# A change to a kernel

A Trainium2 kernel in raw Bass. Each change is traced through the code before it is run; then its result is given, and at the end why.

## The inputs

The reference program's inputs, by name, type and shape:

~~~text
x: float32 [4, 512, 512]
ctx_1024: float32 [4, 512, 256]
L0_attn_wq: float32 [512, 512]
L0_attn_wk: float32 [64, 512]
L0_attn_wv: float32 [64, 512]
L0_attn_wo: float32 [512, 512]
L0_attn_bq: float32 [512]
L0_attn_bk: float32 [64]
L0_attn_bv: float32 [64]
L0_xattn_in_proj_w: float32 [512, 256]
L0_xattn_conv_w: float32 [512, 1, 4]
L0_xattn_conv_b: float32 [512]
L0_xattn_x_proj_w: float32 [48, 512]
L0_xattn_dt_proj_w: float32 [512, 16]
L0_xattn_dt_proj_b: float32 [512]
L0_xattn_A_log: float32 [512, 16]
L0_xattn_D: float32 [512]
L0_ffn_Wg: float32 [1408, 512]
L0_ffn_Wu: float32 [1408, 512]
L0_ffn_Wd: float32 [512, 1408]
L0_ffn_Wr: float32 [8, 512]
L0_ffn_Ag: float32 [8, 16, 512]
L0_ffn_Bg: float32 [8, 1408, 16]
L0_ffn_Au: float32 [8, 16, 512]
L0_ffn_Bu: float32 [8, 1408, 16]
L0_ffn_Ad: float32 [8, 16, 1408]
L0_ffn_Bd: float32 [8, 512, 16]
~~~

## The kernel

This version passes the check below. Parts that the changes do not touch are left out, as marked.

~~~python
from contextlib import ExitStack
import concourse.bass as bass
from concourse import mybir
F32 = mybir.dt.float32
BF16 = mybir.dt.bfloat16
ALU = mybir.AluOpType
ACT = mybir.ActivationFunctionType
AX = mybir.AxisListType
P = 128
BATCH, L, D = 4, 512, 512
HEADS, KV_HEADS, HD = 16, 2, 32
NT = L // P
KT = D // P
MT = HEADS * HD // P
HPT = P // HD
# ... lines 16 to 18 left out
JT = DI // P
NS = 16
RANK = 16
TAPS = 4
DFF = 1408
FT = DFF // P
NE, LR = 8, 16
EPS = 1e-5
SCALE = HD ** -0.5
# ... lines 28 to 36 stand in the diff
def log1p_coefficients(degree):
    import numpy as np
# ... lines 39 to 47 left out
EVALS = len(EVAL)
STEPS = MT * NT * 2
TILES = MT + 1
DOWN = EVALS
ATT = DOWN + FT
SLOTS = ATT + STEPS
NORM_SLOTS = [EVAL_AT[FT - 2 - NT + i, 2] for i in range(NT)]
# ... lines 55 to 64 stand in the diff
    assert used > free
    return min(free + 1, used)
def plan(counts):
    pieces = [("poly", k) for k in range(NPOLY + 2)]
    for n in range(NS):
        pieces += [("mul", n), ("run", n), ("out", n)]
    assert sum(counts) == len(pieces), (sum(counts), len(pieces))
    slots, at, k = [{"dve": [], "bc": [], "decay": [], "add": []} for _ in range(SLOTS)], {}, 0
    for s, count in enumerate(counts):
        for piece in pieces[k:k + count]:
            slots[s]["dve"].append(piece)
            at[piece] = s
        k += count
    for n in range(NS):
        slots[between(at["poly", NPOLY - 4] if n < 2 else at["out", n - 2], at["mul", n])]["bc"].append(n)
        slots[between(at["poly", NPOLY + 1] if n < 2 else at["run", n - 2], at["run", n])]["decay"].append(n)
        slots[at["out", n]]["add"].append(n)
    return slots
def spread_over(total, places):
# ... lines 84 to 117 stand in the diff
        names += [("xin", j) for j in range(JT)] + [("dt", j) for j in range(JT)]
# ... lines 119 to 124 stand in the diff
        names += [("xt2", i) for i in range(NT)] + [("mask", k) for k in range(4)] + [("lowg", 0), ("lowu", 0)]
        if not last:
            for e in range(EVALS):
                names += dt_uses(e)
            names += [("xt", i) for i in range(NT)]
    if not last:
        for f in range(FT):
            if f == 0 and first:
# ... lines 133 to 143 stand in the diff
def decoder_layer(nc, x, ctx_t, wq, wk, wv, wo, w_in, w_x, w_dt, w_lora, w_r, b_down, a_down, w_tiles, w_adapt, w_down,
                  vectors, constants, out, bc_rows):
    with ExitStack() as stack:
        def sb(name, shape, dt=F32):
            return stack.enter_context(nc.sbuf_tensor(name, shape, dt))
        def ps(name, shape):
            return stack.enter_context(nc.psum_tensor(name, shape, F32))
        def sem(name):
            return stack.enter_context(nc.semaphore(name))
# ... lines 153 to 159 left out
        lora_sb = sb("lora_sb", [P, 2, KT, P])
        wr_sb = sb("wr_sb", [P, KT, NE])
        bd_sb = sb("bd_sb", [P, D])
        ad_sb = sb("ad_sb", [P, FT, P])
        vec = sb("vec", [P, V_COLS])
# ... lines 165 to 170 stand in the diff
        rot = cst[:, C_ROT:C_ROT + P]
        cos_t, sin_t = cst[:, C_COS:C_COS + L], cst[:, C_SIN:C_SIN + L]
        xa = sb("xa", [P, NT, D])
# ... lines 174 to 187 stand in the diff
        w_sb = sb("w_sb", [P, 2, WBASE])
        wb_sb = sb("wb_sb", [P, 2, WADAPT])
        wd_sb = sb("wd_sb", [P, 2, D])
        ctx_sb = xn_att[:, 0:CT, :]
        dt_sb = sb("dt_sb", [P, JT, L])
# ... lines 193 to 200 left out
        scrap = sb("scrap", [1, 1])
        scrap_a = sb("scrap_a", [1, 1])
        stats = sb("stats", [P, NT, 6])
# ... lines 204 to 220 stand in the diff
        wd_loaded = [sem(f"wd_loaded{k}") for k in range(2)]
        stored = sem("stored")
        consts_ready = sem("consts_ready")
        conv_halved = sem("conv_halved")
        work_full = [sem("work_full0"), sem("work_full1")]
        work_free = [sem("work_free0"), sem("work_free1")]
        norm_chain = {k: sem("norm_chain_" + k) for k in ("att", "z", "ffn")}
        rstd_ready = {k: sem("rstd_ready_" + k) for k in ("att", "z", "ffn")}
        xn_ready = {k: sem("xn_ready_" + k) for k in ("att", "z", "ffn")}
        xt_ready = {k: sem("xt_ready_" + k) for k in ("att", "ffn")}
# ... lines 231 to 234 left out
        v_moved = sem("v_moved")
        v_turned = sem("v_turned")
# ... lines 237 to 248 stand in the diff
        gated_ready = sem("gated_ready")
        x2_ready = sem("x2_ready")
# ... lines 251 to 264 left out
        scan_chain = sem("scan_chain")
# ... lines 266 to 282 left out
        x3_ready = sem("x3_ready")
# ... lines 284 to 292 left out
            def end(self):
                assert self.n == self.per, (self.semaphore, self.n, self.per)
# ... lines 295 to 301 stand in the diff
                k, before = USES_NEXT[name], None
                return k % 2, i * (len(USES_NEXT) // 2) + (len(USES_FIRST) // 2 + k // 2)
            return k % 2, (before + k) // 2
        def fill(eng, name, b, ffn=False):
            bank, count = use(name, b, ffn)
            if not (isinstance(count, int) and count == 0):
                eng.wait_ge(work_free[bank], count)
            return bank
        def filled(eng, name, b, ffn=False):
            bank, count = use(name, b, ffn)
            eng.wait_ge(work_full[bank], count + 1)
            return bank
        def first_batch(b):
            return isinstance(b, int) and b == 0
        block = stack.enter_context(nc.Block())
        @block.sync
        def _(sp):
# ... lines 319 to 409 left out
        def _(act):
# ... lines 411 to 413 left out
            def conv_tap(b, tiles):
                for j in tiles:
                    bank = filled(act, ("xin", j), b)
                    nc.scalar.activation(xin_sb[:, j, :], ps_w[:, bank, :], ACT.Copy).then_inc(tap_ready, 1)
                    nc.scalar.activation(conv_sb[:, j, :], ps_w[:, bank, :], ACT.Identity,
                                         bias=conv_half[:, 16 + j:17 + j],
                                         scale=conv_half[:, TAPS * j + 3:TAPS * j + 4]).then_inc(work_free[bank], 1)
# ... lines 421 to 453 left out
            def load_bc(b, slot):
                for n in slot["bc"]:
                    if n == 0:
                        act.wait_ge(bc_stored, 16 * b + 16)
                    if n >= 2:
                        act.wait_ge(scan_chain, b * 3 * NS + 3 * (n - 2) + 3)
                    elif not first_batch(b):
                        act.wait_ge(scan_chain, b * 3 * NS)
                    pair = bc_rows.rearrange("(c n) l -> n c l", c=2)[n]
                    act.dma_start(bc_sb[:, n % 2, :, :], pair.unsqueeze(0).to_broadcast([P, 2, L]))\
                        .then_inc(bc_loaded[n % 2], 16)
            def make_decay(b, slot):
                for n in slot["decay"]:
                    if n == 0:
                        act.wait_ge(dt_ready, b + 1)
                    if n >= 2:
                        act.wait_ge(scan_chain, b * 3 * NS + 3 * (n - 2) + 2)
                    for j in range(JT):
                        nc.scalar.activation(decay[:, n % 2, j, 1:L], dt_sb[:, j, 1:L], ACT.Exp,
                                             scale=decay_rate[:, j, n:n + 1]).then_inc(decay_ready, 1)
# ... lines 474 to 479 left out
            def move_raw(b, n):
                bank = filled(act, ("raw", n), b)
                if n >= 2:
                    act.wait_ge(qk_ready, b * TILES + n - 1)
                    act.wait_ge(v_turned, b + 1)
                elif not first_batch(b):
                    act.wait_ge(down_ready, b)
                bias = q_bias[:, n - 1:n] if n > 0 else vec[:, V_BK:V_BK + 1]
                nc.scalar.activation(q_raw[:, n % 2, :], ps_w[:, bank, :], ACT.Identity, bias=bias,
                                     scale=SCALE if n > 0 else 1.0).then_inc(work_free[bank], 1)
            def project(b, f):
                n = projections(f)[0]
                if n is not None:
                    move_raw(b, n)
                if projections(f)[2] == 0:
                    act.wait_ge(v_full, b + 1)
                    act.wait_ge(qk_ready, b * TILES + 1)
# ... lines 497 to 539 stand in the diff
                act.wait_ge(xn_ready["z"], b * NT + i + 1)
                nc.scalar.activation(silu_z[i], hz[:, i, :], ACT.Tanh, scale=0.5).then_inc(tanh_z, 1)
            def ffn_masks(t):
                act.wait_ge(router_shift, t + 1)
                nc.scalar.activation(rt[:, 1, :, :], rt[:, 0, :, :], ACT.Exp).then_inc(router_exp, 1)
                for k in range(4):
                    bank = filled(act, ("mask", k), t, True)
                    nc.scalar.activation(mask_t[:, k, :], ps_w[:, bank, :], ACT.Copy).then_inc(work_free[bank], 1)
# ... lines 548 to 555 left out
            act.dma_start(vec[:], vectors).then_inc(loaded["vec"], 16)
            act.dma_start(wdt_sb[:], w_dt).then_inc(loaded["mamba"], 16)
            act.dma_start(cst[:], constants).then_inc(loaded["const"], 16)
            act.dma_start(wq_sb[:], wq).then_inc(loaded["att"], 16)
            act.wait_ge(loaded["vec"], 16)
            nc.scalar.activation(decay_rate[:], vec[:, V_AL:V_AL + JT * NS].rearrange("p (j n) -> p j n", n=NS),
                                 ACT.Exp).then_inc(consts_ready, 1)
            act.wait_ge(conv_halved, 1)
            conv_tap(0, range(JT))
# ... lines 565 to 570 stand in the diff
            for f in range(FT):
                if f == 0:
                    transposed("att", "xt", 0, False)
                load_bc(0, PLAN_FIRST[DOWN + f])
                project(0, f)
# ... lines 576 to 584 stand in the diff
                conv_gate(t + 1)
# ... lines 586 to 604 left out
        def _(pe):
            def project_in(b, tiles):
                pe.wait_ge(loaded["ctx"], 16 * b + 16)
                for j in tiles:
                    bank = fill(pe, ("xin", j), b)
                    for k in range(CT):
                        mm = nc.tensor.matmul(ps_w[:, bank, :], win_sb[:, k, j * P:(j + 1) * P], ctx_sb[:, k, :],
                                              start=(k == 0), stop=(k == CT - 1))
                    mm.then_inc(work_full[bank], 1)
            def project_x(b):
                for j in range(JT):
                    pe.wait_ge(u_ready, b * JT + j + 1)
                    mm = nc.tensor.matmul(ps_b[:, 1, :], wx_sb[:, j, :], u_sb[:, j, :],
                                          start=(j == 0), stop=(j == JT - 1))
                mm.then_inc(xdbl_full, 1)
            def project_dt(b, tiles):
                if 0 in tiles:
                    pe.wait_ge(xdt_ready, b + 1)
                for j in tiles:
                    bank = fill(pe, ("dt", j), b)
                    nc.tensor.matmul(ps_w[:, bank, :], wdt_sb[:, j * P:(j + 1) * P], xdt_sb[:],
                                     start=True, stop=True).then_inc(work_full[bank], 1)
            def transpose_normed(kind, name, b, ffn):
                src = xn if ffn else xn_att
                for i in range(NT):
                    pe.wait_ge(xn_ready[kind], b * NT + i + 1)
                    bank = fill(pe, (name, i), b, ffn)
                    for k in range(KT):
                        mm = nc.tensor.transpose(ps_w[:, bank, k * P:(k + 1) * P], src[:, i, k * P:(k + 1) * P], ident)
                    mm.then_inc(work_full[bank], 1)
            def xt_moved(name, b, ffn):
# ... lines 636 to 647 stand in the diff
                pe.wait_ge(work_free[raw_bank], raw_count + 1)
# ... lines 649 to 737 stand in the diff
                mm.then_inc(work_full[bank], 1)
            def transpose_gated(t):
                pe.wait_ge(gated_ready, t * JT + JT)
                for i in range(NT):
                    bank = fill(pe, ("yt", i), t, True)
                    for j in range(JT):
                        mm = nc.tensor.transpose(ps_w[:, bank, j * P:(j + 1) * P], silu_z[j][:, i * P:(i + 1) * P], ident)
                    mm.then_inc(work_full[bank], 1)
            def base(t, f):
# ... lines 747 to 751 left out
                for half, at in ((0, WG), (1, WU)):
                    for k in range(KT):
                        mm = nc.tensor.matmul(ps_a[:, 2 * (f % 2) + half, :],
# ... lines 755 to 757 left out
            def add_slot(t, f, k):
# ... lines 759 to 762 left out
                for half, at in ((0, BG), (1, BU)):
                    mm = nc.tensor.matmul(ps_a[:, 2 * (f % 2) + half, :], wb_sb[:, f % 2, at:at + P],
# ... lines 765 to 797 left out
            def ffn_tiles(t, b, slots):
# ... lines 799 to 820 left out
                for f in range(FT):
                    of_slot = (FT - f % 2 + 1) // 2
                    pe.wait_ge(wd_loaded[f % 2], 16 * (t * of_slot + f // 2 + 1))
                    for i in range(NT):
                        mm = nc.tensor.matmul(ps_a[:, i, :], hb[:, f, i * P:(i + 1) * P], wd_sb[:, f % 2, :],
                                              start=(f == 0), stop=False, skip_group_check=True)
                    mm.then_inc(wd_used, 1)
# ... lines 828 to 830 left out
                for i in range(NT):
                    nc.tensor.matmul(ps_a[:, i, :], down_low[:, i * P:(i + 1) * P], bd_sb[:],
                                     start=False, stop=True, skip_group_check=True).then_inc(out_full, 1)
            pe.wait_ge(loaded["in"], 16)
            project_in(0, range(JT))
# ... lines 836 to 842 stand in the diff
                project(0, f)
# ... lines 844 to 850 stand in the diff
                ffn_masks(t)
# ... lines 852 to 854 left out
            transpose_gated(BATCH - 1)
# ... lines 856 to 859 left out
        def _(dve):
            tt, ts, stt = nc.vector.tensor_tensor, nc.vector.tensor_scalar, nc.vector.scalar_tensor_tensor
            def deviation(kind, b, src, i):
                at = (b * NT + i) * 3
# ... lines 864 to 892 left out
            def scan_piece(b, piece):
# ... lines 894 to 928 left out
                else:
                    dve.wait_ge(scan_chain, base + 2)
                    row = bc_sb[:, n % 2, 1, :].unsqueeze(1).to_broadcast([P, JT, L])
                    tt(state[:, n % 2, :, :], state[:, n % 2, :, :], row, ALU.mult).then_inc(scan_chain, 1)
            def rotate_tile(b, n):
                raw_bank, raw_count = use(("raw", n), b)
                dve.wait_ge(work_free[raw_bank], raw_count + 1)
                tt(rope_tmp, q_raw[:, n % 2, :], cos_t, ALU.mult).then_inc(rope_chain, 1)
                bank = filled(dve, ("back", n), b)
                part = q_t[:, n - 1, :] if n > 0 else k_t
                tt(part, ps_w[:, bank, :], sin_t, ALU.mult).then_inc(work_free[bank], 1)
                dve.wait_ge(rope_chain, b * TILES + n + 1)
                bank, count = use(("back", n), b)
                dve.wait_ge(work_free[bank], count + 1)
# ... lines 943 to 973 stand in the diff
                        deviation("z", b, xa, i)
                    if 1 <= i < NT + 1:
# ... lines 976 to 1003 stand in the diff
                stt(silu_z[j], silu_z[j], 1.0, hz[:, j, :], ALU.add, ALU.mult).then_inc(z_chain, 1)
                if j == 0:
                    dve.wait_ge(y_added, 16 * (b * NS + NS))
                dve.wait_ge(z_chain, b * NT + j + 1)
                stt(silu_z[j], y_sb[:, j, :], 0.5, silu_z[j], ALU.mult, ALU.mult).then_inc(gated_ready, 1)
            def second_sum(t):
                for i in range(NT + 1):
                    if i < NT:
                        bank, count = use(("yt", i), t, True)
                        dve.wait_ge(work_full[bank], count + 1)
                        tt(xb[:, i, :], ps_w[:, bank, :], xa[:, i, :], ALU.add).then_inc(work_free[bank], 1)
# ... lines 1015 to 1019 left out
            def route(t):
# ... lines 1021 to 1028 left out
                raw = ps_b[:, 0, 0:NT * NE].rearrange("p (i e) -> p i e", i=NT)
# ... lines 1030 to 1074 left out
            def weigh_down(t):
# ... lines 1076 to 1079 left out
                tt(down_low, mask_t[:, 2, :], mask_t[:, 3, :], ALU.add).then_inc(down_ready, 1)
                chain.end()
            def finish(t):
                for i in range(NT):
                    dve.wait_ge(out_full, t * NT + i + 1)
                    stt(xb[:, i, :], ps_a[:, i, :], 0.5, xb[:, i, :], ALU.mult, ALU.add).then_inc(x3_ready, 1)
            dve.wait_ge(loaded["vec"], 16)
            ts(q_bias[:], vec[:, V_BQ:V_BQ + MT], SCALE, None, ALU.mult)
# ... lines 1088 to 1097 stand in the diff
                rotate(0, f)
                for piece in PLAN_FIRST[DOWN + f]["dve"]:
                    scan_piece(0, piece)
            attention(0, PLAN_FIRST)
            for t in range(BATCH - 1):
# ... lines 1103 to 1132 left out
def constant_table():
# ... lines 1134 to 1137 left out
    half = HD // 2
    for m in range(P):
        if m % HD < half:
            c[m + half, C_ROT + m] = -1.0
# ... lines 1142 to 1149 stand in the diff
    c[:, C_SIN:C_SIN + L] = np.sin(ang)
    c[:, C_CAND:C_CAND + NE] = np.arange(NE, 0, -1)
    c[:, C_HALF:C_HALF + NT] = -0.5
    return c
def kernel(**inputs):
# ... lines 1155 to 1158 left out
    def rows(w):
# ... lines 1160 to 1187 left out
    ], axis=1)
# ... lines 1189 to 1217 left out
~~~

## The check

Each version is built for the chip and then run in the instruction-level simulator with its race detector on. The run must end, and the outputs must be finite and agree with the reference within bounds. A version can fail by a data race, a semaphore race, a deadlock, NaN or inf, wrong values, a read of memory that it has not written, or a refusal by the build. The simulator fills memory that was never written with NaN and refuses most reads of bytes that still belong to an earlier tile.

## Change 1, to the kernel above

~~~diff
--- before.py
+++ after.py
@@ -28,9 +28,9 @@
 NEG = -1e30
 WG, WU, WBASE = 0, KT * P, 2 * KT * P
 BG, BU, WADAPT = 0, P, 2 * P
-C_ID, C_ROT, C_MASK, C_SEL, C_COS, C_SIN = 0, 128, 256, 384, 416, 928
-C_CAND, C_HALF = 1440, 1448
-C_COLS = 1452
+C_ID, C_ROT, C_MASK, C_MASK_T, C_COS, C_SIN = 0, 128, 256, 384, 512, 1024
+C_CAND, C_HALF = 1536, 1544
+C_COLS = 1548
 V_CW, V_CB, V_DTB, V_AL, V_D, V_BQ, V_BK, V_BV = 0, 16, 20, 24, 88, 92, 96, 97
 V_COLS = V_BV + 1
 VD = KV_HEADS * HD
@@ -55,10 +55,12 @@
 DT_SLOTS = (2, 3)
 POLY_AT = 4
 LAST_TILE = FT - 1
-PV_AT = 5
-OUT_AT = (STEPS - 1, STEPS + 1, STEPS + 2, STEPS + 3)
 XIN_EARLY = JT - 1
+GROUPS = MT * NT
+HALF = L // 2
 def between(free, used):
+    if used >= ATT:
+        return max(free + 1, used - 2)
     for s in range(free + 1, used):
         if s >= EVALS or EVAL[s][1] == 1:
             return s
@@ -84,34 +86,33 @@
     return [(k + 1) * total // places - k * total // places for k in range(places)]
 PIECES = NPOLY + 2 + 3 * NS
 IN_EVALS = [(0, 2, 1)[k] if e >= POLY_AT and f <= LAST_TILE else 0 for e, (f, k) in enumerate(EVAL)]
-IN_DOWN = 22
+IN_DOWN = 13
+IN_MAXIMA = 0
 FREE_DOWN = 1
-LAST_STEPS = 1
+LAST_STEPS = 2
 EARLY_FIRST = [5, 5]
 IN_DOWN_FIRST = 13
-PLAN_FIRST = plan([0] * DOWN + EARLY_FIRST + spread_over(IN_DOWN_FIRST - sum(EARLY_FIRST), FT - 2) +
-                  spread_over(PIECES - IN_DOWN_FIRST, STEPS - LAST_STEPS) + [0] * LAST_STEPS)
+PLAN_FIRST = plan([0] * DOWN + EARLY_FIRST + spread_over(IN_DOWN_FIRST - sum(EARLY_FIRST), FT - 2) + [0] * GROUPS +
+                  spread_over(PIECES - IN_DOWN_FIRST, GROUPS - LAST_STEPS) + [0] * LAST_STEPS)
 PLAN_NEXT = plan(IN_EVALS + spread_over(IN_DOWN, FT - FREE_DOWN) + [0] * FREE_DOWN +
-                 spread_over(PIECES - sum(IN_EVALS) - IN_DOWN, STEPS - LAST_STEPS) + [0] * LAST_STEPS)
+                 spread_over(IN_MAXIMA, GROUPS) +
+                 spread_over(PIECES - sum(IN_EVALS) - IN_DOWN - IN_MAXIMA, GROUPS - LAST_STEPS) + [0] * LAST_STEPS)
 def projections(f):
     raw = f - 1 if 1 <= f <= 2 else None
     back = f - 2 if 2 <= f <= 3 else None
     return raw, back, {3: 0, 4: 1}.get(f)
-def late_projections(s):
-    m, at = divmod(s, 2 * NT)
-    if m + 1 >= MT:
-        return None, None, None
-    return [m + 2 if at == k else None for k in (1, 3, 4)]
+def group(g):
+    m, k = divmod(g, NT)
+    return m, NT - 1 - k, k
+def late_tile(g):
+    m, _, k = group(g)
+    return (m + 2, k) if m + 1 < MT and k < 3 else (None, None)
+def pair_of(u):
+    return u % 3
 def tile_heads(m):
     return [g * HEADS // KV_HEADS + 2 * m + k for g in range(KV_HEADS) for k in range(HPT // KV_HEADS)]
 def dt_uses(e):
     return [("dt", j) for j in range(JT) if DT_SLOTS[j * len(DT_SLOTS) // JT] == e]
-def out_tiles(s):
-    return [OUT_AT.index(s)] if s in OUT_AT else []
-def value_groups(s):
-    if s == PV_AT + STEPS - 3:
-        return [STEPS // 2 - 1]
-    return [(s - PV_AT) // 2] if PV_AT <= s < PV_AT + STEPS - 3 and (s - PV_AT) % 2 == 0 else []
 def uses_of(first, last):
     names = []
     if first:
@@ -119,6 +120,7 @@
     else:
         if not last:
             names += [("xin", j) for j in range(XIN_EARLY)]
+        names += [("op", i) for i in range(NT)]
         names += [("yt", i) for i in range(NT)]
         if not last:
             names += [("xin", j) for j in range(XIN_EARLY, JT)]
@@ -133,11 +135,9 @@
                 names += [("xt", i) for i in range(NT)]
             raw, back, _ = projections(f)
             names += [("raw", raw)] * (raw is not None) + [("back", back)] * (back is not None)
-        for s in range(STEPS + 4):
-            raw, back, _ = late_projections(s)
-            names += [("raw", raw)] * (raw is not None) + [("back", back)] * (back is not None)
-            names += [("pv", g) for g in value_groups(s)]
-            names += [("op", i) for i in out_tiles(s)]
+        for g in range(GROUPS):
+            n, k = late_tile(g)
+            names += [("raw", n)] * (k == 0) + [("back", n)] * (k == 2)
     return {name: k for k, name in enumerate(names)}
 USES_FIRST, USES_NEXT, USES_LAST = uses_of(True, False), uses_of(False, False), uses_of(False, True)
 assert len(USES_FIRST) % 2 == 0 and len(USES_NEXT) % 2 == 0
@@ -165,6 +165,8 @@
         cst = sb("cst", [P, C_COLS])
         ident_b = sb("ident_b", [P, P], BF16)
         mask_b = sb("mask_b", [P, P], BF16)
+        mask_t_b = sb("mask_t_b", [P, P], BF16)
+        ones = sb("ones", [P, MT, HD])
         decay_rate = sb("decay_rate", [P, JT, NS])
         conv_half = sb("conv_half", [P, 20])
         ident = cst[:, C_ID:C_ID + P]
@@ -174,14 +176,15 @@
         xb = sb("xb", [P, NT, D])
         xt = sb("xt", [P, KT, L])
         r1 = sb("r1", [P, 12, L])
-        probs, xn, hb = r1[:, 0:4, :], r1[:, 8:12, :], r1[:, 0:FT, :]
+        xn, hb = r1[:, 8:12, :], r1[:, 0:FT, :]
+        probs_t = [r1[:, 0:HPT, :], r1[:, HPT:2 * HPT, :]]
         attn_t, down_low = xn, r1[:, FT, :]
         xn_att = sb("xn_att", [P, NT, D])
         r2 = sb("r2", [P, 15, L])
-        probs_t = [r1[:, 4 + k, :] for k in range(4)] + [r2[:, 4 + k, :] for k in range(4)]
         k_t, q_t, q_raw, rope_tmp = r2[:, 0, :], r2[:, 8:12, :], r2[:, 12:14, :], r2[:, 14, :]
         gate, hk, low, mask_t = r2[:, 0:2, :], r2[:, 2:6, :], r2[:, 6:10, :], r2[:, 10:14, :]
         expanded = r2[:, 2:6, :]
+        max_rows, inverse = r2[:, 6, :], r2[:, 7, :]
         hz = r2[:, 0:4, :]
         silu_z = [r2[:, k, :] for k in (8, 9, 10, 12)]
         v_sb = sb("v_sb", [P, NT, KV_HEADS * HD])
@@ -204,17 +207,18 @@
         mv = sb("mv", [P, NT, 2])
         var_eps = sb("var_eps", [P, NT])
         rstd = sb("rstd", [P, NT])
-        neg_max = sb("neg_max", [P, 2, 2])
+        neg_max = sb("neg_max", [P, NT, P])
         q_bias = sb("q_bias", [P, MT])
-        row_sum = sb("row_sum", [P, 2, 2])
-        row_inv = sb("row_inv", [P, 4, HPT])
         rt = sb("rt", [P, 8, NT, NE])
         rs = sb("rs", [P, 8, NT])
         ps_a = ps("ps_a", [P, 4, L])
-        def score_place(s, k):
-            return ps_a[:, 2 * (s % 2) + k, 0:(s // 2 % NT + 1) * P]
         ps_b = ps("ps_b", [P, 2, L])
         ps_w = ps("ps_w", [P, 2, L])
+        def score_banks(u):
+            if pair_of(u) < 2:
+                return ps_a[:, 2 * pair_of(u):2 * pair_of(u) + 2, :]
+            return ps_b[:] if u < STEPS else ps_w[:]
+        sums, values = ps_b[:, 0, :], ps_b[:, 1, :]
         loaded = {k: sem("loaded_" + k) for k in ("vec", "const", "in", "att", "mamba", "ffn", "ctx", "x")}
         w_loaded = [sem(f"w_loaded{k}") for k in range(2)]
         wb_loaded = [sem(f"wb_loaded{k}") for k in range(2)]
@@ -237,12 +241,17 @@
         v_ready = sem("v_ready")
         scores_ready = sem("scores_ready")
         neg_max_ready = sem("neg_max_ready")
+        max_turned = sem("max_turned")
+        max_moved = sem("max_moved")
+        weights_full = sem("weights_full")
         exp_done = sem("exp_done")
-        inv_chain = sem("inv_chain")
-        pt_full = sem("pt_full")
-        pt_ready = sem("pt_ready")
         pv_done = sem("pv_done")
-        inv_moved = sem("inv_moved")
+        pv_full = sem("pv_full")
+        pv_moved = sem("pv_moved")
+        inverse_ready = sem("inverse_ready")
+        spread_full = sem("spread_full")
+        attn_ready = sem("attn_ready")
+        ones_cleared = sem("ones_cleared")
         x1_ready = sem("x1_ready")
         tanh_z = sem("tanh_z")
         z_chain = sem("z_chain")
@@ -295,7 +304,7 @@
         def use(name, b, ffn=False):
             if ffn and isinstance(b, int) and b == BATCH - 1:
                 k, before = USES_LAST[name], len(USES_FIRST) + (BATCH - 1) * len(USES_NEXT)
-            elif not ffn and isinstance(b, int) and b == 0:
+            elif not ffn and b == 0:
                 k, before = USES_FIRST[name], 0
             else:
                 i = b if ffn else b - 1
@@ -497,43 +506,37 @@
                     nc.scalar.activation(q_raw[:, 0, :], ps_b[:, 0, :], ACT.Identity,
                                          bias=vec[:, V_BV:V_BV + 1]).then_inc(v_moved, 1)
             def attention(b, slots):
-                def exponents(s):
-                    i = (s // 2) % NT
-                    act.wait_ge(neg_max_ready, b * STEPS + s + 1)
-                    if s >= 2:
-                        act.wait_ge(inv_chain, b * STEPS + s - 1)
-                    for k in range(2):
-                        if s >= 2:
-                            act.wait_ge(pt_full, b * 2 * STEPS + 2 * (s - 2) + k + 1)
-                        nc.scalar.activation(probs[:, (2 * s + k) % 4, 0:(i + 1) * P],
-                                             score_place(s, k), ACT.Exp,
-                                             bias=neg_max[:, s % 2, k:k + 1],
-                                             accum_out=row_sum[:, s % 2, k:k + 1]).then_inc(exp_done, 1)
-                def move_transposed(s):
-                    i = (s // 2) % NT
-                    for k in range(2):
-                        act.wait_ge(pt_full, b * 2 * STEPS + 2 * s + k + 1)
-                        if s >= 4:
-                            act.wait_ge(pv_done, b * (STEPS // 2) + s // 2 - 1)
-                        nc.scalar.activation(probs_t[(2 * s + k) % 8][:, 0:(i + 1) * P],
-                                             ps_b[:, k, 0:(i + 1) * P], ACT.Copy).then_inc(pt_ready, 1)
-                def move_output(g):
-                    m, i = g // NT, g % NT
-                    bank = filled(act, ("pv", g), b)
-                    nc.scalar.activation(attn_t[:, m, i * P:(i + 1) * P], ps_w[:, bank, P:2 * P], ACT.Copy)\
-                        .then_inc(inv_moved, 1)
-                for s in range(STEPS + 4):
-                    if 2 <= s < STEPS + 2:
-                        move_transposed(s - 2)
-                    if s < STEPS:
-                        load_bc(b, slots[ATT + s])
-                        exponents(s)
-                        if late_projections(s)[0] is not None:
-                            move_raw(b, late_projections(s)[0])
-                    for g in value_groups(s):
-                        move_output(g)
-                    if s < STEPS:
-                        make_decay(b, slots[ATT + s])
+                for g in range(GROUPS):
+                    load_bc(b, slots[ATT + g])
+                    n, k = late_tile(g)
+                    if k == 1:
+                        move_raw(b, n)
+                    make_decay(b, slots[ATT + g])
+                act.wait_ge(max_turned, b + 1)
+                nc.scalar.activation(max_rows, values, ACT.Copy).then_inc(max_moved, 1)
+                def exponents(n):
+                    kt = n % NT
+                    width = L - kt * P
+                    for p in range(2):
+                        act.wait_ge(weights_full, b * STEPS + 2 * n + p + 1)
+                        if n >= 2 and p == 0:
+                            act.wait_ge(pv_done, b * GROUPS + n - 1)
+                        nc.scalar.activation(probs_t[n % 2][:, 2 * p:2 * p + 2, 0:width],
+                                             score_banks(STEPS + 2 * n + p)[:, :, 0:width], ACT.Exp)\
+                            .then_inc(exp_done, 1)
+                def move_values(m):
+                    act.wait_ge(pv_full, b * MT + m + 1)
+                    nc.scalar.activation(attn_t[:, m, :], values, ACT.Copy).then_inc(pv_moved, 1)
+                for n in range(GROUPS):
+                    exponents(n)
+                    if n > 0 and n % NT == 0:
+                        move_values(n // NT - 1)
+                    load_bc(b, slots[ATT + GROUPS + n])
+                    make_decay(b, slots[ATT + GROUPS + n])
+                move_values(MT - 1)
+                if b + 1 < BATCH:
+                    act.wait_ge(scan_chain, (b + 1) * 3 * NS - 1)
+                    conv_tap(b + 1, range(XIN_EARLY))
                 for i in range(NT - 1):
                     gate_z(b, i)
             def gate_z(b, i):
@@ -565,6 +568,7 @@
             act.wait_ge(loaded["const"], 16)
             nc.scalar.activation(ident_b[:], ident, ACT.Copy).then_inc(consts_ready, 1)
             nc.scalar.activation(mask_b[:], cst[:, C_MASK:C_MASK + P], ACT.Copy).then_inc(consts_ready, 1)
+            nc.scalar.activation(mask_t_b[:], cst[:, C_MASK_T:C_MASK_T + P], ACT.Copy).then_inc(consts_ready, 1)
             conv_gate(0)
             split_first(0)
             softplus_parts(0, range(JT))
@@ -576,9 +580,8 @@
                 make_decay(0, PLAN_FIRST[DOWN + f])
             attention(0, PLAN_FIRST)
             for t in range(BATCH - 1):
-                conv_tap(t + 1, [0])
                 gate_z(t, NT - 1)
-                conv_tap(t + 1, range(1, JT))
+                conv_tap(t + 1, range(XIN_EARLY, JT))
                 transposed("ffn", "xt2", t, True)
                 ffn_masks(t)
                 evaluate(t, 0)
@@ -636,12 +639,16 @@
                 for i in (NT - 2, NT - 1):
                     bank, count = use((name, i), b, ffn)
                     pe.wait_ge(work_free[bank], count + 1)
-            def project_raw(b, n):
-                bank = fill(pe, ("raw", n), b)
-                for k in range(KT):
+            def project_raw(b, n, ks=range(KT)):
+                if ks[0] == 0:
+                    bank = fill(pe, ("raw", n), b)
+                bank = use(("raw", n), b)[0]
+                for k in ks:
                     w = wq_sb[:, k, (n - 1) * P:n * P] if n > 0 else wk_sb[:, k, :]
-                    mm = nc.tensor.matmul(ps_w[:, bank, :], w, xt[:, k, :], start=(k == 0), stop=(k == KT - 1))
-                mm.then_inc(work_full[bank], 1)
+                    mm = nc.tensor.matmul(ps_w[:, bank, :], w, xt[:, k, :], start=(k == 0), stop=(k == KT - 1),
+                                          skip_group_check=True)
+                if ks[-1] == KT - 1:
+                    mm.then_inc(work_full[bank], 1)
             def rotate_raw(b, n):
                 bank = fill(pe, ("back", n), b)
                 raw_bank, raw_count = use(("raw", n), b)
@@ -649,89 +656,137 @@
                 nc.tensor.matmul(ps_w[:, bank, :], rot, q_raw[:, n % 2, :], start=True, stop=True)\
                     .then_inc(work_full[bank], 1)
             def project(b, f):
-                raw, back, values = projections(f)
+                raw, back, turn = projections(f)
                 if raw is not None:
                     if raw == 0:
                         xt_moved("xt", b, False)
                     project_raw(b, raw)
                 if back is not None:
                     rotate_raw(b, back)
-                if values == 0:
+                if turn == 0:
                     if not first_batch(b):
                         pe.wait_ge(down_ready, b)
                     for k in range(KT):
                         mm = nc.tensor.matmul(ps_b[:, 0, :], wv_sb[:, k, :], xt[:, k, :],
                                               start=(k == 0), stop=(k == KT - 1))
                     mm.then_inc(v_full, 1)
-                if values == 1:
+                if turn == 1:
                     pe.wait_ge(v_moved, b + 1)
                     for i in range(NT):
                         mm = nc.tensor.transpose(ps_b[:, 0, i * P:(i + 1) * P], q_raw[:, 0, i * P:(i + 1) * P], ident)
                     mm.then_inc(v_turned, 1)
+            def head_rows(j):
+                return slice(j * HD, (j + 1) * HD)
             def attention(b, slots):
-                pe.wait_ge(v_ready, b + 1)
-                def scores(s):
-                    m, i, pair = s // (2 * NT), (s // 2) % NT, s % 2
-                    if s % (2 * NT) == 0:
+                def scores(g):
+                    m, i, k = group(g)
+                    if k == 0:
                         pe.wait_ge(qk_ready, b * TILES + m + 2)
-                    if s >= 2:
-                        pe.wait_ge(exp_done, b * 2 * STEPS + 2 * (s - 2) + 2)
-                    elif not first_batch(b):
-                        pe.wait_ge(x3_ready, b * NT - 2 + 2 * s)
+                    if g == 0 and not first_batch(b):
+                        pe.wait_ge(x3_ready, b * NT)
+                    if g == 1:
+                        pe.wait_ge(v_ready, b + 1)
+                    if 2 * g + 1 >= 3:
+                        pe.wait_ge(neg_max_ready, b * STEPS + 2 * g - 1)
                     width = (i + 1) * P
-                    for k in range(2):
-                        rows = slice((2 * pair + k) * HD, (2 * pair + k + 1) * HD)
-                        nc.tensor.matmul(score_place(s, k), q_t[rows, m, i * P:(i + 1) * P], k_t[rows, 0:width],
-                                         start=True, stop=False, tile_position=(rows.start, 0))
-                    for k in range(2):
-                        mm = nc.tensor.matmul(score_place(s, k)[:, i * P:width], ident_b[:], mask_b[:],
+                    for j in range(HPT):
+                        nc.tensor.matmul(score_banks(2 * g + j // 2)[:, j % 2, 0:width],
+                                         q_t[head_rows(j), m, i * P:(i + 1) * P], k_t[head_rows(j), 0:width],
+                                         start=True, stop=False, tile_position=(j * HD, 0))
+                    for j in range(HPT):
+                        mm = nc.tensor.matmul(score_banks(2 * g + j // 2)[:, j % 2, i * P:width], ident_b[:], mask_b[:],
                                               start=False, stop=True)
-                    mm.then_inc(scores_ready, 1)
-                def transpose_probs(s):
-                    i = (s // 2) % NT
-                    for k in range(2):
-                        pe.wait_ge(exp_done, b * 2 * STEPS + 2 * s + k + 1)
-                        if s >= 1:
-                            pe.wait_ge(pt_ready, b * 2 * STEPS + 2 * (s - 1) + k + 1)
-                        for kt in range(i + 1):
-                            mm = nc.tensor.transpose(ps_b[:, k, kt * P:(kt + 1) * P],
-                                                     probs[:, (2 * s + k) % 4, kt * P:(kt + 1) * P], ident)
-                        mm.then_inc(pt_full, 1)
-                def weigh_values(g):
-                    m, i = g // NT, g % NT
-                    bank = fill(pe, ("pv", g), b)
-                    pe.wait_ge(pt_ready, b * 2 * STEPS + 4 * g + 4)
-                    pe.wait_ge(inv_chain, b * STEPS + 2 * g + 2)
+                        if j % 2 == 1:
+                            mm.then_inc(scores_ready, 1)
+                for g in range(GROUPS):
+                    n, k = late_tile(g)
+                    if k in (0, 1):
+                        project_raw(b, n, range(2 * k, 2 * k + 2))
+                    if k == 2:
+                        rotate_raw(b, n)
+                    scores(g)
+                def turn_maxima():
+                    for k in range(NT):
+                        if k >= NT - 2:
+                            pe.wait_ge(neg_max_ready, b * STEPS + STEPS - 2 * (NT - 1 - k))
+                        i = NT - 1 - k
+                        mm = nc.tensor.transpose(values[:, i * P:(i + 1) * P], neg_max[:, i, :], ident)
+                    mm.then_inc(max_turned, 1)
+                def weights(n):
+                    m, kt = n // NT, n % NT
+                    width = L - kt * P
+                    for p in range(2):
+                        before = STEPS + 2 * n + p - 3
+                        if before < STEPS:
+                            pe.wait_ge(neg_max_ready, b * STEPS + before + 1)
+                        else:
+                            pe.wait_ge(exp_done, b * STEPS + before - STEPS + 1)
+                    if n == 0:
+                        for bank in range(2):
+                            pe.wait_ge(work_free[bank], (len(USES_FIRST) + b * len(USES_NEXT)) // 2)
                     for j in range(HPT):
-                        nc.tensor.matmul(ps_w[j * HD:(j + 1) * HD, bank, P:2 * P],
-                                         row_inv[:, g % 4, j:j + 1].to_broadcast([P, HD]), ident,
-                                         start=True, stop=True, tile_position=(0, j * HD))
-                    for kt in range(i + 1):
+                        nc.tensor.matmul(score_banks(STEPS + 2 * n + j // 2)[:, j % 2, 0:width],
+                                         k_t[head_rows(j), kt * P:(kt + 1) * P], q_t[head_rows(j), m, kt * P:L],
+                                         start=True, stop=False, tile_position=(j * HD, 0))
+                    for j in range(HPT):
+                        nc.tensor.matmul(score_banks(STEPS + 2 * n + j // 2)[:, j % 2, 0:P], ident_b[:], mask_t_b[:],
+                                         start=False, stop=False)
+                    if n == 0:
+                        pe.wait_ge(max_moved, b + 1)
+                    for j in range(HPT):
+                        pick = ident[head_rows(j), j * HD + m:j * HD + m + 1].to_broadcast([HD, P])
+                        mm = nc.tensor.matmul(score_banks(STEPS + 2 * n + j // 2)[:, j % 2, 0:width],
+                                              pick, max_rows[head_rows(j), kt * P:L],
+                                              start=False, stop=True, tile_position=(j * HD, 0))
+                        if j % 2 == 1:
+                            mm.then_inc(weights_full, 1)
+                def weigh_values(n):
+                    m, kt = n // NT, n % NT
+                    width = L - kt * P
+                    pe.wait_ge(exp_done, b * STEPS + 2 * n + 2)
+                    if kt == 0 and m > 0:
+                        pe.wait_ge(pv_moved, b * MT + m)
+                    for j in range(HPT):
+                        mm = nc.tensor.matmul(values[head_rows(j), kt * P:L], v_sb[:, kt, j // 2 * HD:(j // 2 + 1) * HD],
+                                              probs_t[n % 2][:, j, 0:width], start=(kt == 0), stop=(kt == NT - 1),
+                                              tile_position=(0, j * HD), skip_group_check=True)
+                    if kt == NT - 1:
+                        mm.then_inc(pv_full, 1)
+                    for j in range(HPT):
+                        mm = nc.tensor.matmul(sums[head_rows(j), kt * P:L], ones[:, m, :],
+                                              probs_t[n % 2][:, j, 0:width], start=(n == 0), stop=(n == GROUPS - 1),
+                                              tile_position=(0, j * HD), skip_group_check=True)
+                    mm.then_inc(pv_done, 1)
+                def spread_inverse(half):
+                    pe.wait_ge(inverse_ready, 2 * b + half + 1)
+                    for m in range(MT):
                         for j in range(HPT):
-                            mm = nc.tensor.matmul(ps_w[j * HD:(j + 1) * HD, bank, 0:P],
-                                                  v_sb[:, kt, j // 2 * HD:(j // 2 + 1) * HD],
-                                                  probs_t[4 * (g % 2) + j][:, kt * P:(kt + 1) * P],
-                                                  start=(kt == 0), stop=(kt == i), tile_position=(0, j * HD))
-                    mm.then_inc(work_full[bank], 1)
-                    nc.tensor.nop().then_inc(pv_done, 1)
-                for s in range(STEPS + 4):
-                    if s < STEPS:
-                        scores(s)
-                    if 2 <= s < STEPS + 2:
-                        transpose_probs(s - 2)
-                    raw, back, _ = late_projections(s)
-                    if raw is not None:
-                        project_raw(b, raw)
-                    if back is not None:
-                        rotate_raw(b, back)
-                    for g in value_groups(s):
-                        weigh_values(g)
-                    for i in out_tiles(s):
-                        project_out(b, i)
+                            pick = ident[:, j * HD + 8 * m:j * HD + 8 * m + 1].to_broadcast([P, HD])
+                            mm = nc.tensor.matmul(ps_a[head_rows(j), 2 * half + m // 2,
+                                                       m % 2 * HALF:(m % 2 + 1) * HALF],
+                                                  pick, inverse[:, half * HALF:(half + 1) * HALF],
+                                                  start=True, stop=True, tile_position=(0, j * HD),
+                                                  skip_group_check=True)
+                    mm.then_inc(spread_full, 1)
+                turn_maxima()
+                weights(0)
+                for n in range(GROUPS):
+                    if n + 1 < GROUPS:
+                        weights(n + 1)
+                    weigh_values(n)
+                pe.wait_ge(exp_done, (b + 1) * STEPS)
+                for half in range(2):
+                    if b + 1 < BATCH:
+                        project_in(b + 1, [half])
+                    spread_inverse(half)
+                if b + 1 < BATCH:
+                    project_in(b + 1, range(2, XIN_EARLY))
+                for i in range(NT):
+                    project_out(b, i)
             def project_out(b, i):
-                bank = fill(pe, ("op", i), b)
-                pv_bank, pv_count = use(("pv", (MT - 1) * NT + i), b)
-                pe.wait_ge(work_free[pv_bank], pv_count + 1)
+                bank = fill(pe, ("op", i), b, True)
+                if i % 2 == 0:
+                    pe.wait_ge(attn_ready, 2 * b + i // 2 + 1)
                 for m in range(MT):
                     mm = nc.tensor.matmul(ps_w[:, bank, :], attn_t[:, m, i * P:(i + 1) * P], wo_sb[:, m, :],
                                           start=(m == 0), stop=(m == MT - 1))
@@ -836,7 +891,7 @@
             pe.wait_ge(loaded["mamba"], 32)
             project_x(0)
             project_dt(0, range(JT))
-            pe.wait_ge(consts_ready, 4)
+            pe.wait_ge(consts_ready, 6)
             pe.wait_ge(loaded["att"], 64)
             transpose_normed("att", "xt", 0, False)
             for f in range(FT):
@@ -844,7 +899,6 @@
             attention(0, PLAN_FIRST)
             pe.wait_ge(loaded["ffn"], 64)
             for t in range(BATCH - 1):
-                project_in(t + 1, range(XIN_EARLY))
                 transpose_gated(t)
                 project_in(t + 1, range(XIN_EARLY, JT))
                 ffn_head(t)
@@ -943,31 +997,30 @@
                 tt(part, part, rope_tmp, ALU.add).then_inc(qk_ready, 1)
                 dve.wait_ge(qk_ready, b * TILES + n + 1)
             def rotate(b, f):
-                _, n, values = projections(f)
+                _, n, turn = projections(f)
                 if n is not None:
                     rotate_tile(b, n)
-                if values == 1:
+                if turn == 1:
                     dve.wait_ge(v_turned, b + 1)
                     nc.vector.tensor_copy(v_sb[:], ps_b[:, 0, :].rearrange("p (i d) -> p i d", i=NT)[:, :, 0:VD])\
                         .then_inc(v_ready, 1)
             def attention(b, slots):
-                def maxima(s):
-                    i = (s // 2) % NT
-                    dve.wait_ge(scores_ready, b * STEPS + s + 1)
+                def maxima(g):
+                    m, i, _ = group(g)
                     width = (i + 1) * P
-                    both = ps_a[:, 2 * (s % 2):2 * (s % 2) + 2, 0:width]
-                    nc.vector.tensor_reduce(neg_max[:, s % 2, :], both, AX.X, ALU.max, negate=True)\
-                        .then_inc(neg_max_ready, 1)
-                def invert_sums(s):
-                    dve.wait_ge(exp_done, b * 2 * STEPS + 2 * s + 2)
-                    nc.vector.reciprocal(row_inv[:, (s // 2) % 4, 2 * (s % 2):2 * (s % 2) + 2], row_sum[:, s % 2, :])\
-                        .then_inc(inv_chain, 1)
-                def divide(g):
-                    m, i = g // NT, g % NT
-                    bank = use(("pv", g), b)[0]
-                    dve.wait_ge(inv_moved, b * MT * NT + g + 1)
-                    place = attn_t[:, m, i * P:(i + 1) * P]
-                    tt(place, ps_w[:, bank, 0:P], place, ALU.mult).then_inc(work_free[bank], 1)
+                    for p in range(2):
+                        dve.wait_ge(scores_ready, b * STEPS + 2 * g + p + 1)
+                        place = neg_max[:, i, :].rearrange("p (j c) -> p j c", c=HD)[:, 2 * p:2 * p + 2, m]
+                        nc.vector.tensor_reduce(place, score_banks(2 * g + p)[:, :, 0:width], AX.X, ALU.max,
+                                                negate=True).then_inc(neg_max_ready, 1)
+                def invert(half):
+                    part = slice(half * HALF, (half + 1) * HALF)
+                    nc.vector.reciprocal(inverse[:, part], sums[:, part]).then_inc(inverse_ready, 1)
+                def divide(half):
+                    dve.wait_ge(spread_full, 2 * b + half + 1)
+                    place = attn_t[:, :, half * HALF:(half + 1) * HALF]
+                    tt(place, place, ps_a[:, 2 * half:2 * half + 2, :].rearrange("p a (b l) -> p (a b) l", b=2),
+                       ALU.mult).then_inc(attn_ready, 1)
                 def gate_stages(i):
                     if i < NT:
                         first_sum(b, i)
@@ -976,28 +1029,30 @@
                         scaled("z", b, xa, hz, i - 1)
                     if i >= 2:
                         gate_y(b, i - 2)
-                for s in range(STEPS + 4):
-                    if s < STEPS:
-                        maxima(s)
-                    if 1 <= s <= STEPS:
-                        invert_sums(s - 1)
-                    if late_projections(s)[2] is not None:
-                        rotate_tile(b, late_projections(s)[2])
-                    if s < STEPS:
-                        for piece in slots[ATT + s]["dve"]:
-                            scan_piece(b, piece)
-                    for g in value_groups(s):
-                        divide(g)
-                    for i in out_tiles(s):
-                        gate_stages(i)
-                gate_stages(NT)
-                gate_stages(NT + 1)
+                for g in range(GROUPS):
+                    n, k = late_tile(g)
+                    if k == 2:
+                        rotate_tile(b, n)
+                    maxima(g)
+                    for piece in slots[ATT + g]["dve"]:
+                        scan_piece(b, piece)
+                for n in range(GROUPS):
+                    for piece in slots[ATT + GROUPS + n]["dve"]:
+                        scan_piece(b, piece)
+                dve.wait_ge(pv_done, (b + 1) * GROUPS)
+                invert(0)
+                invert(1)
+                dve.wait_ge(pv_moved, (b + 1) * MT)
+                divide(0)
+                divide(1)
+                for i in range(NT + 2):
+                    gate_stages(i)
                 if not first_batch(b):
                     dve.wait_ge(stored, b * 16 * NT)
             def first_sum(b, i):
-                bank = filled(dve, ("op", i), b)
+                bank = filled(dve, ("op", i), b, True)
                 tt(xa[:, i, :], ps_w[:, bank, :], xa[:, i, :], ALU.add).then_inc(work_free[bank], 1)
-                bank, count = use(("op", i), b)
+                bank, count = use(("op", i), b, True)
                 dve.wait_ge(work_free[bank], count + 1)
             def gate_y(b, j):
                 dve.wait_ge(tanh_z, b * NT + j + 1)
@@ -1088,10 +1143,16 @@
             ts(conv_half[:], vec[:, V_CW:V_CW + 20], 0.5, None, ALU.mult).then_inc(conv_halved, 1)
             dve.wait_ge(consts_ready, 1)
             ts(decay_rate[:], decay_rate[:], -1.0, None, ALU.mult).then_inc(consts_ready, 1)
+            nc.vector.memset(neg_max[:], 0.0)
+            nc.vector.memset(ones[:], 0.0).then_inc(ones_cleared, 1)
+            dve.wait_ge(ones_cleared, 1)
+            for m in range(MT):
+                nc.vector.memset(ones[:, m, 8 * m:8 * m + 8], 1.0)
+            nc.vector.tensor_copy(scrap[:], vec[0:1, 0:1]).then_inc(consts_ready, 1)
             dve.wait_ge(conv_halved, 1)
             convolve(0, range(JT))
             activate(0)
-            dve.wait_ge(consts_ready, 4)
+            dve.wait_ge(consts_ready, 6)
             dve.wait_ge(loaded["x"], 16)
             normalize("att", 0, xa, xn_att)
             for f in range(FT):
@@ -1142,8 +1203,7 @@
         else:
             c[m - half, C_ROT + m] = 1.0
     c[:, C_MASK:C_MASK + P] = np.where(p[None, :] <= p[:, None], 0.0, NEG)
-    for k in range(32, P):
-        c[k, C_SEL + k % 32] = 1.0
+    c[:, C_MASK_T:C_MASK_T + P] = c[:, C_MASK:C_MASK + P].T
     inv = (np.float32(10000.0) ** (-np.arange(half, dtype=np.float32) / np.float32(half))).astype(np.float32)
     ang = (np.arange(L, dtype=np.float32)[None, :] * inv[p % half][:, None]).astype(np.float32)
     c[:, C_COS:C_COS + L] = np.cos(ang)
~~~

### Trace

1. Diff in order.
- Constants: C_SEL goes; C_MASK_T sits at 384:512; cos, sin, cand and half move; C_COLS is 1548.
- Plan: GROUPS=16, `between` gets a branch for `used >= ATT`, and IN_DOWN, LAST_STEPS and both plans change.
- Uses: "pv" is removed, "op" moves to the ffn side before "yt", and late tiles come from `late_tile`.
- Buffers: mask_t_b, ones [P,4,32], neg_max [P,4,128]; probs_t is r1 rows 0:8; max_rows and inverse are r2 rows 6 and 7.
- PSUM: `score_banks(u)` rotates ps_a 0-1, ps_a 2-3, then ps_b (u<32) or ps_w; sums and values are ps_b banks 0 and 1.
- Semaphores: nine or so new ones; the old inv_chain, pt_full, pt_ready and inv_moved go.
- ACT, PE and DVE attention are rewritten as two passes (row maxima, then transposed weights); three conv_tap and project_in tiles move into attention.
- Preamble: memsets of neg_max and ones; consts_ready target is 6.

2. Constants. consts_ready gets exp 1, negate 1, ident_b 1, mask_b 1, mask_t_b 1 and the scrap copy 1, which is 6. DVE's wait for 1 comes before its own increments; on ACT the exp is first. The ones memset is followed by `dve.wait_ge(ones_cleared, 1)` before the partial memsets. The neg_max memset is in front of it on the same strict FIFO. Columns 0:128, 128:256, 256:384, 384:512, 512:1024, 1024:1536, 1536:1544 and 1544:1548 do not overlap.

3. Uses. FIRST loses 16 pv and 4 op, so parity stays; NEXT loses 16 pv and keeps 4 op. PE issues xin0, xin1, xin2, then op0..3, then yt, then xin3, as `uses_of` lists them. For b=3, `use(..., True)` takes USES_LAST, where op comes first. Late tiles: g=0,1 project halves of n=2, ACT moves at k=1, g=2 rotates; n=3 and n=4 follow at m=1 and 2. Counts agree.

4. Algebra of the second pass. Transposing neg_max[:, i, :] gives row j*32+m, columns i*128... The pick `ident[head_rows(j), j*HD+m]` broadcast to 128 columns adds that row to every key. mask_t_b is mask transposed, on the diagonal block. `ones[:, m, 8m:8m+8]` puts sums of head (m,j) in rows j*32+8m..+7, zeros elsewhere; n=0 starts over the full 512 width. spread picks row j*32+8m. Values start at kt=0, also full width. For has_written, different heads j are in different quadrants, and start on one quadrant leaves the others, as the Trainium skill's PSUM page states. Finite and right.

5. Could slots be reused too early in the first pass? u=3 (g=1) needs u=0 read: `wait_ge(neg_max_ready, 2g-1)` is 1. At g=15, u=30 and 31 need u=27 and 28: the wait is 29, satisfied after u=28. u=2 on ps_b at g=1 waits v_ready. g=0 waits x3_ready b*4. All closed.

6. Second pass. n=0: before=29,30, so neg_max_ready 30 and 31. n=1: 31 gives neg_max_ready 32, and 32 gives exp_done 1. n=15: before=59,60, so exp_done 28 and 29. ps_w is first used at u=32 after both work_free waits for (FIRST+b*NEXT)/2, which cover every use of batch b. exponents(n) waits pv_done n-1, so probs_t[n%2] was read by n-2. values is rewritten at n=4 after pv_moved 1, and ACT issues move_values(0) after exponents(4), which needs only weights(4), issued before weigh_values(3). No cycle.

7. What stands between the first-pass readers of ps_b and `turn_maxima`? The last ps_b user is u=29 (29%3=2): g=14, p=1, i=1, width 256. DVE reads it with `tensor_reduce(place, score_banks(2*g+p)[:, :, 0:width]` over both banks of ps_b; its completion makes neg_max_ready 30. PE afterwards runs scores(15), whose wait is 2*15-1=29, so it needs u=28 only. g=15 has late_tile (None, None) and k=3, so no qk_ready wait. Then turn_maxima at k=0 and k=1 has no wait; only `if k >= NT - 2` asks 30 and 32.

8. The operands at k=0 and k=1 are sound: neg_max[:,3,:] is finished by u=25 (count 26), neg_max[:,2,:] by u=27 (count 28). The destination is `values[:, i*P:(i+1)*P]`, ps_b bank 1, columns 384:512 and 256:384, all 128 partitions. DVE may at that moment still read u=29 from bank 1, columns 0:256. Bytes are disjoint, the bank and quadrants are the same.

9. Does any other line order them? PE's last knowledge of DVE is count 29, and u=29's reduce comes directly after u=28's on DVE. ACT's max_turned wait comes later. Nothing orders them. The Trainium skill's PSUM page says a TensorE write and a VectorE read of one bank and quadrant collide even at disjoint columns, and asks for guards by bank. In time, the reduce covers 512 elements at one per cycle, over half a microsecond, while PE has only eight width-128 matmuls of scores(15) before the transposes. Overlap is plausible in every batch. If the detector compared bytes alone, this place would be silent.

10. Remaining banks. sums is first written in weigh_values(0), after 30. values is overwritten there after exp_done 2, behind ACT's max_rows copy. spread_inverse writes ps_a after exp_done is full; divide(0) reads banks 0-1 while half 1 writes 2-3. project_in writes ps_w after all exponents. These are guarded by whole bank.

11. SBUF aliases. hz rows 0:4 overwrite k_t only after pv_done 16(b+1). inverse row 7 is written after the same wait. attn_t halves are read after attn_ready 1 and 2. max_rows is written after max_turned.

12. ACT's early conv_tap waits scan_chain 48(b+1)-1, that is run(15) done but not out(15). What xin_sb and conv_sb alias is left out, so no finding. The SP waits for ctx are left out too. In `plan`, the bc span is four pieces apart; NPOLY is unseen, so slot sharing is not judged.

13. Weighing: deadlock and wrong values find no support. The one printed gap is at the first two transposes of turn_maxima against DVE's read of u=29 in ps_b bank 1. It is met in batch 0. The forecast is a PSUM bank conflict reported as a data race, with the reservation that disjoint columns might not be counted.

Verdict before the run: it fails with a data race (chance of passing: 42 in 100).

### Result

The version failed with a data race.

~~~text
PsumBankConflict: PSUM bank conflict (core 0): PE WRITE(ps_b) and the earlier DVE READ(ps_b) both use PSUM bank 5, partitions 0-31, and nothing orders them: the earlier instruction is DVE instruction #106 and engine PE is only synchronized with DVE instructions through #105.
Prior Instruction I-6788 : DVE TensorReduce wait:S[scores_ready]>=30 out=[dt.float32@neg_max_set+195:[[512, 128], [32, 2]]] in=[dt.float32@ps_b_set:[[1024, 128], [512, 2], [1, 256]]] op=AluOpType.max axis=AxisListType.X negate=True  update:S[neg_max_ready]++1
Current Instruction I-2542 :  PE Matmult out=[dt.float32@ps_b_set+896:[[1024, 128], [1, 128]]] in=[dt.float32@cst_set:[[1548, 128], [1, 128]], dt.float32@neg_max_set+384:[[512, 128], [1, 128]]] start_tensor_calc=True stop_tensor_calc=True is_transpose=True tile_size=(128, 128) tile_position=(0, 0) 
~~~

## Trying a fix

Steps 7 to 9 found this fault: PE's write at ps_b+896 is the k=0 transpose into bank 5, DVE #106 is u=29's reduce, and count 29 reaches only #105. A repair can supply count 30 before k=0; that also guards k=1 and k=2.

~~~diff
--- before.py
+++ after.py
@@ -708,6 +708,6 @@
                 def turn_maxima():
                     for k in range(NT):
-                        if k >= NT - 2:
-                            pe.wait_ge(neg_max_ready, b * STEPS + STEPS - 2 * (NT - 1 - k))
+                        if k in (0, NT - 1):
+                            pe.wait_ge(neg_max_ready, b * STEPS + STEPS - 2 * (k == 0))
                         i = NT - 1 - k
                         mm = nc.tensor.transpose(values[:, i * P:(i + 1) * P], neg_max[:, i, :], ident)
~~~

Count 30 now precedes all four transposes, so u=29's read of ps_b is finished; it also completes neg_max[:, 1, :], and the last transpose keeps 32. DVE reaches 30 from scores issued at g=14, before this wait, so no cycle arises. The risk lies in faults the stop hid: the early project_in and conv_tap rest on left-out waits for ctx and left-out buffer aliases. The printed second pass looks guarded, so passing is more likely than not. Chance of passing: 77 in 100.

The patched version passed the check.

The run confirms that count 30 before k=0 removes the reported conflict and that no second fault was hidden behind it in the simulator; the patched version was not run on a chip. The patch cures the fault: the transposes at k=0 and k=1 give up their possible overlap with the reduction of u=29, which bank 5 does not allow. The reservations about early `project_in` and `conv_tap` brought no failure.

## Why change 1 failed

The rule that decides comes from the Trainium skill's PSUM page: two engines must be ordered per bank and quadrant, not per byte.

Before the change, DVE's row maxima in attention were read from ps_a alone. The transposes went into ps_b, from s=1 on behind ACT's copies through `pt_ready`, so they shared no bank with those reductions.

A chip would be exposed too: the page reports an error status and mostly wrong data for the colliding reader when the accesses coincide. Their timing in this kernel was not run on a chip.

The trace in hindsight. Steps 7 to 9 decided it.

Step 6 has one false clause. It says exponents(4) "needs only weights(4)". It also waits for `pv_done` b*GROUPS+3, posted by weigh_values(2). That is issued earlier, so its finding of no cycle stands.

The result settles step 9's doubt about a detector that compares bytes alone: it counts disjoint columns of one bank. The patched version shows that, in the simulator, nothing else here trips the check, step 12's early conv_tap and unseen NPOLY included; step 12 rested on left-out lines and claimed no finding.

To carry over. When a PSUM bank is reused for a new result, check that the first write is ordered after every other engine's earlier reads and writes of that bank in the quadrants it writes, even at other columns. A wait that only makes the operand ready does not cover the destination.
